# A change to a kernel

A Trainium2 kernel in raw Bass. Each change is traced through the code before it is run; then its result is given, and at the end why.

## The inputs

From the reference program:

~~~python
kernel_name = 'mk_adj_resnorm_d2_adj_r2_05a495'
~~~

The reference program's inputs, by name, type and shape:

~~~text
x: float32 [64, 128, 128]
adj: float32 [128, 128]
L0_gnn_Wg0: float32 [128, 128]
L0_gnn_bg0: float32 [128]
L0_gnn_Wg1: float32 [128, 128]
L0_gnn_bg1: float32 [128]
L0_gnn_Wih: float32 [4, 512, 128]
L0_gnn_Whh: float32 [4, 512, 128]
L0_gnn_bih: float32 [4, 512]
L0_gnn_bhh: float32 [4, 512]
L1_gnn_W1: float32 [256, 128]
L1_gnn_b1: float32 [256]
L1_gnn_g1: float32 [256]
L1_gnn_be1: float32 [256]
L1_gnn_W2: float32 [128, 256]
L1_gnn_b2: float32 [128]
L1_gnn_g2: float32 [128]
L1_gnn_be2: float32 [128]
~~~

## The kernel

This version passes the check below. Parts that the changes do not touch are left out, as marked.

~~~python
import concourse.bass as bass
from concourse import mybir
from concourse.alu_op_type import AluOpType as ALU
from contextlib import ExitStack
F32 = mybir.dt.float32
F32R = mybir.dt.float32r
ACT = mybir.ActivationFunctionType
AX = mybir.AxisListType
B, T, D = 64, 128, 128
HID = 256
HALVES = HID // D
GATES = 4
I, F, G, O = range(GATES)
SKIPS = 4
NB = 4
COLS = NB * T
SLOTS = 2
CHUNKS = B // NB
EPS = 1e-5
FUNCS = {I: ACT.Sigmoid, F: ACT.Sigmoid, G: ACT.Tanh, O: ACT.Sigmoid}
ROW_BIH, ROW_BHH = 0, SKIPS * GATES
ROW_BG0 = 2 * SKIPS * GATES
# ... lines 23 to 28 left out
NROWS = ROW_BE2 + 1
def lstm_plan(p):
    windows = T // p
    per_chunk = 8 if windows % 16 == 0 else 7
    return per_chunk, windows // (per_chunk * SLOTS)
def gates_of(step):
    return [I, G, O] if step == 0 else [I, G, F, O]
def need(engine, counter, value):
    if not (isinstance(value, int) and value <= 0):
        engine.wait_ge(counter, value)
def at_chunk(j, stage):
    c = j - stage
    return None if isinstance(c, int) and not 0 <= c < CHUNKS else c
def pipelined(engine, lag, unroll, iteration):
    first = -(-(lag + SLOTS) // unroll) * unroll
    for j in range(first):
        iteration(j, j % unroll)
    with engine.Fori(first, CHUNKS - unroll + 1, unroll) as j:
        for n in range(unroll):
            iteration(j + n, n)
    for j in range(CHUNKS, CHUNKS + lag):
        iteration(j, j % unroll)
def build(nc, x, adj, Wg0, bg0, Wg1, bg1, Wih, Whh, bih, bhh, W1, b1, g1, be1, W2, b2, g2, be2, out):
# ... lines 52 to 54 left out
    with kept:
        def sb(name, shape, dt=F32, where=kept):
            return where.enter_context(nc.sbuf_tensor(name, shape, dt))
        def sem(name):
            return kept.enter_context(nc.semaphore(name))
        H_hi = sb("H_hi", [128, T, B], F32R)
        H_lo = sb("H_lo", [128, T, B], F32R)
        ident = sb("ident", [128, 128])
# ... lines 63 to 67 left out
        bank = [kept.enter_context(nc.psum_tensor(f"bank{n}", [128, COLS], F32)) for n in range(8)]
# ... lines 69 to 78 left out
def first_gnn(nc, sb, sem, mem, bank, x_v, adj, Wg0, bg0, Wg1, bg1, Wih, Whh, bih, bhh, W1, b1, g1, be1,
# ... lines 80 to 82 left out
    NG = len(P1_GATES)
    def tile(name, shape, dt=F32):
        return sb(name, shape, dt, mem)
# ... lines 86 to 96 left out
    ones = tile("ones", [128, 128])
    agg_bias = tile("agg_bias", [128, 1, T])
    rows = tile("rows", [NROWS, D])
    w1_nat = tile("w1_nat", [128, HALVES, D])
    w2_nat = tile("w2_nat", [128, HALVES, D])
    GROUPS = [(0, 0)] + [(p, k) for p in range(1, SKIPS) for k in range(2)]
# ... lines 103 to 119 left out
    ones_made = sem("ones_made")
# ... lines 121 to 128 left out
    agg_made, agg_out = sem("agg_made"), sem("agg_out")
# ... lines 130 to 136 left out
    P_ADJ, P_ROWS, P_W, P_HAT, P_LSTM = 1, 2, 3, 4, 5
    LATE = {CHUNKS + k: (1 + 2 * k, 2 + 2 * k) for k in range(len(GROUPS) // 2)}
    def group_bank(n):
        return agg_bank if n and n % 2 == 0 else spare
    def by_gate(ap):
        return ap.rearrange("p (g d) -> p g d", g=GATES)
    with nc.Block() as block:
        @block.sync
        def _(sp):
            sp.dma_start(adj_sb[:, :], adj).then_inc(adj_in, 16)
            for k in range(SLOTS):
                sp.dma_start(xs[k][:, :, :], x_v[:, k * NB:(k + 1) * NB, :]).then_inc(x_in[k], 16)
            sp.dma_start(wg0[:, :], Wg0).then_inc(wg_in, 16)
            sp.dma_start(wg1[:, :], Wg1).then_inc(wg_in, 16)
            sp.dma_start(bg1_row[:, :], bg1.rearrange("(o d) -> o d", o=1)).then_inc(wg_in, 16)
            sp.dma_start(w1_nat[:, :, :], W1.rearrange("(n h) d -> h n d", n=HALVES)).then_inc(small_in, 16)
            sp.dma_start(w2_nat[:, :, :], W2.rearrange("o (n h) -> o n h", n=HALVES)).then_inc(small_in, 16)
            with sp.Fori(SLOTS, CHUNKS - SLOTS + 1, SLOTS) as c:
                for k in range(SLOTS):
                    sp.wait_ge(agg_made, c + (k - SLOTS + 1))
                    sp.dma_start(xs[k][:, :, :], x_v[:, bass.ds((c + k) * NB, NB), :]).then_inc(x_in[k], 16)
        @block.gpsimd
        def _(pool):
            nc.gpsimd.memset(ident[:, :], 0.0).then_inc(ident_zero, 1)
            nc.gpsimd.memset(ones[:, :], 1.0).then_inc(ones_made, 1)
            pool.wait_ge(ident_zero, 1)
            nc.gpsimd.affine_select(out=ident[:, :], in_=ident[:, :], compare_op=ALU.not_equal, fill=1.0, base=0,
                                    pattern=[[-1, 128]], channel_multiplier=1).then_inc(ident_made, 1)
        @block.tensor
        def _(pe):
            def weight_group(n):
                pe.wait_ge(w_in[n], 16)
                need(pe, prep_lo, n - 1)
                for g in range(GATES):
                    last = nc.tensor.transpose(group_bank(n)[:, g * D:(g + 1) * D], w_nat[n][:, g, :], ident[:, :])
                last.then_inc(prep_made, 1)
# ... lines 173 to 238 left out
        def _(act):
            for n, (p, k) in enumerate(GROUPS):
                if n == 1:
                    act.dma_start(rows[ROW_BIH:ROW_BHH, :], bih.rearrange("p (g h) -> (p g) h", g=GATES)).then_inc(rows_in, 16)
                    act.dma_start(rows[ROW_BHH:ROW_BG0, :], bhh.rearrange("p (g h) -> (p g) h", g=GATES)).then_inc(rows_in, 16)
                    for row, v, size in ((ROW_BG0, bg0, 1), (ROW_B1, b1, HALVES), (ROW_G1, g1, HALVES), (ROW_BE1, be1, HALVES),
                                         (ROW_B2, b2, 1), (ROW_G2, g2, 1), (ROW_BE2, be2, 1)):
                        act.dma_start(rows[row:row + size, :], v.rearrange("(n h) -> n h", n=size)).then_inc(rows_in, 16)
                act.dma_start(w_nat[n][:, :, :], (Wih, Whh)[k][p].rearrange("(g h) d -> h g d", g=GATES)).then_inc(w_in[n], 16)
            def weight_group(n):
                p, k = GROUPS[n]
                act.wait_ge(prep_made, P_LSTM + n)
                nc.scalar.copy(w_hi[p][k][:, :, :], by_gate(group_bank(n)[:, :])).then_inc(prep_hi, 1)
            def early(j):
                if j == 0:
                    act.wait_ge(dve_prep, 5)
                    nc.scalar.activation(degs[:, 6:7], degs[:, 4:5], ACT.Sqrt).then_inc(root_out, 1)
                if j == 1:
                    act.wait_ge(prep_made, P_W)
                    nc.scalar.copy(w1T[:, :, :], bank[2][:, 0:2 * D].rearrange("p (n d) -> p n d", n=HALVES))
                    nc.scalar.copy(w2T[:, :, :], bank[2][:, 2 * D:4 * D].rearrange("p (n d) -> p n d", n=HALVES)).then_inc(act_prep, 1)
                if j == 2:
                    weight_group(0)
            act.wait_ge(prep_made, P_ADJ)
            nc.scalar.copy(adjT[:, :], bank[0][:, 0:T]).then_inc(act_prep, 1)
            nc.scalar.copy(bg1_all[:, 0, :], bank[0][:, 128:256])
            nc.scalar.copy(a_normT[:, :], bank[0][:, 256:384]).then_inc(act_prep, 1)
            def iteration(j, n):
                lstm = at_chunk(j, CELL)
                if lstm is not None:
                    need(act, state_made, lstm)
                    for k, g in enumerate(P1_GATES):
                        act.wait_ge(gates_made, lstm * NG + (k + 1))
                        nc.scalar.activation(gate[g][:, :], gate_bank[g][:, :], FUNCS[g],
                                             bias=gate_bias[:, g:g + 1]).then_inc(gates_out, 1)
                c, k = at_chunk(j, H2), (n - H2) % SLOTS
                if c is not None:
                    act.wait_ge(h2_made, c + 1)
                    nc.scalar.activation(h2_hi[k][:, :], h2_bank[:, :], ACT.Relu).then_inc(h2_hi_out, 1)
                if lstm is not None:
                    act.wait_ge(cell_made, lstm + 1)
                    nc.scalar.activation(cell_tanh[:, :], cell[:, :], ACT.Tanh).then_inc(tanh_out, 1)
                c = at_chunk(j, H1)
                if c is not None:
                    act.wait_ge(pre1_out, c + 1)
                    nc.scalar.activation(h1[:, :, :], pre1[:, :, :], ACT.Relu).then_inc(h1_out, 1)
                c = at_chunk(j, AGG)
                if c is not None:
                    act.wait_ge(agg_made, c + 1)
                    nc.scalar.copy(agg[:, :], agg_bank[:, :]).then_inc(agg_out, 1)
                if isinstance(j, int):
                    early(j)
                    for n in LATE.get(j, ()):
                        weight_group(n)
            pipelined(act, CELL, SLOTS, iteration)
# ... lines 294 to 296 left out
            def step(ins):
                done[0] += 1
                ins.then_inc(dve_prep, 1)
                dve.wait_ge(dve_prep, done[0])
            def weight_group(n):
                p, k = GROUPS[n]
                dve.wait_ge(prep_hi, n + 1)
                nc.vector.tensor_tensor(w_lo[p][k][:, :, :], by_gate(group_bank(n)[:, :]), w_hi[p][k][:, :, :].bitcast(F32),
                                        ALU.subtract).then_inc(prep_lo, 1)
# ... lines 306 to 368 left out
def lstms(nc, sb, sem, mem, bank, H_hi, H_lo, gate_bias, w_hi, w_lo):
# ... lines 370 to 384 left out
    START = 2
# ... lines 386 to 392 left out
    def positions(buf, i, p, per_chunk, x, step):
        first = i * (SLOTS * per_chunk) + x * per_chunk
        grouped = buf[:, 0:T // p * p, :].rearrange("d (w s) b -> d w s b", s=p)
        return grouped[:, bass.ds(first, per_chunk), step, :]
    def earlier(i, p):
        covered, read = (SLOTS * lstm_plan(q)[0] * q for q in (p - 1, p))
        return i * (read // covered) + -(-read // covered)
    with nc.Block() as block:
        @block.gpsimd
        def _(pool):
            for counters in (gates_made, gates_out, cell_made, tanh_out, state_out, forgot, split):
                for x in range(SLOTS):
                    pool.sem_inc(counters[x], START)
        @block.tensor
        def _(pe):
            for p, per_chunk, iters, at, per in plan:
                n = per_chunk * B
                with pe.Fori(0, iters) as i:
                    if p > 2:
                        _, _, _, at0, per0 = plan[p - 3]
                        for y in range(SLOTS):
                            pe.wait_ge(state_out[y], earlier(i, p) * per0["steps"] + at0["steps"])
                    gate_no = 0
                    for step in range(p):
                        gates = gates_of(step)
                        for x in range(SLOTS):
                            pe.wait_ge(gates_out[x], i * per["gates"] + (at["gates"] + gate_no))
                            in_hi = positions(H_hi, i, p, per_chunk, x, step)
                            in_lo = positions(H_lo, i, p, per_chunk, x, step)
                            for g in gates:
                                ps = bank[x * GATES + g][:, 0:n]
                                nc.tensor.matmul(ps, w_hi[p - 1][0][:, g, :], in_hi, start=True, stop=False)
                                nc.tensor.matmul(ps, w_hi[p - 1][0][:, g, :], in_lo, start=False, stop=False)
                                last = nc.tensor.matmul(ps, w_lo[p - 1][0][:, g, :], in_hi, start=False, stop=step == 0)
                                if step == 0:
                                    last.then_inc(gates_made[x], 1)
                        if step > 0:
                            for x in range(SLOTS):
                                pe.wait_ge(state_out[x], i * per["steps"] + (at["steps"] + step))
                                for g in gates:
                                    ps = bank[x * GATES + g][:, 0:n]
                                    nc.tensor.matmul(ps, w_hi[p - 1][1][:, g, :], state_hi[x][:, 0:n], start=False, stop=False)
                                    nc.tensor.matmul(ps, w_hi[p - 1][1][:, g, :], state_lo[x][:, 0:n], start=False, stop=False)
                                    nc.tensor.matmul(ps, w_lo[p - 1][1][:, g, :], state_hi[x][:, 0:n],
                                                     start=False, stop=True).then_inc(gates_made[x], 1)
                        gate_no += len(gates)
        @block.scalar
        def _(act):
            for p, per_chunk, iters, at, per in plan:
                n = per_chunk * B
                def gate_functions(i, x, step, gate_no, which):
                    for k in which:
                        g, j = gates_of(step)[k], (p - 1) * GATES + gates_of(step)[k]
                        act.wait_ge(gates_made[x], i * per["gates"] + (at["gates"] + gate_no + k + 1))
                        nc.scalar.activation(act_sb[x][g][:, 0:n], bank[x * GATES + g][:, 0:n], FUNCS[g],
                                             bias=gate_bias[:, j:j + 1]).then_inc(gates_out[x], 1)
                def tanh_of_cell(i, x, step):
                    act.wait_ge(cell_made[x], i * per["steps"] + (at["steps"] + step + 1))
                    nc.scalar.activation(cell_tanh[x][:, 0:n], cell[x][:, 0:n], ACT.Tanh).then_inc(tanh_out[x], 1)
                with act.Fori(0, iters) as i:
                    gate_no = 0
                    for step in range(p):
                        count = len(gates_of(step))
                        for x in range(SLOTS):
                            if step == 0:
                                act.wait_ge(split[x], i * (2 * per["steps"]) + (2 * (at["steps"] - START) + START - 1))
                            gate_functions(i, x, step, gate_no, range(2))
                            if x > 0:
                                tanh_of_cell(i, x - 1, step)
                            gate_functions(i, x, step, gate_no, range(2, count))
                        tanh_of_cell(i, SLOTS - 1, step)
                        gate_no += count
        @block.vector
        def _(dve):
            base_forgot = START
            for p, per_chunk, iters, at, per in plan:
                n = per_chunk * B
                per_forgot = 2 * (p - 1)
                def cell_input(i, x, step, gate_no):
                    gate = act_sb[x]
                    dve.wait_ge(gates_out[x], i * per["gates"] + (at["gates"] + gate_no + 2))
                    target, counter = (cell[x], cell_made[x]) if step == 0 else (cell_in[x], forgot[x])
                    nc.vector.tensor_tensor(target[:, 0:n], gate[I][:, 0:n], gate[G][:, 0:n], ALU.mult).then_inc(counter, 1)
                def cell_update(i, x, step, gate_no):
                    gate = act_sb[x]
                    dve.wait_ge(gates_out[x], i * per["gates"] + (at["gates"] + gate_no + 3))
                    nc.vector.tensor_tensor(cell[x][:, 0:n], gate[F][:, 0:n], cell[x][:, 0:n], ALU.mult).then_inc(forgot[x], 1)
                    dve.wait_ge(forgot[x], i * per_forgot + (base_forgot + 2 * step))
                    nc.vector.tensor_tensor(cell[x][:, 0:n], cell[x][:, 0:n], cell_in[x][:, 0:n], ALU.add).then_inc(cell_made[x], 1)
                def new_state(i, x, step, gate_no):
                    dve.wait_ge(gates_out[x], i * per["gates"] + (at["gates"] + gate_no + len(gates_of(step))))
                    dve.wait_ge(tanh_out[x], i * per["steps"] + (at["steps"] + step + 1))
                    nc.vector.tensor_tensor(state[x][:, 0:n], act_sb[x][O][:, 0:n], cell_tanh[x][:, 0:n],
                                            ALU.mult).then_inc(split[x], 1)
                def split_state(i, x, step):
                    if step == p - 1:
                        to_hi = positions(H_hi, i, p, per_chunk, x, step)
                        to_lo = positions(H_lo, i, p, per_chunk, x, step)
                        st = state[x][:, 0:n].rearrange("p (w b) -> p w b", b=B)
                    else:
                        to_hi, to_lo, st = state_hi[x][:, 0:n], state_lo[x][:, 0:n], state[x][:, 0:n]
                    done = i * (2 * per["steps"]) + 2 * (at["steps"] - START + step) + START
                    dve.wait_ge(split[x], done + 1)
                    nc.vector.tensor_copy(to_hi, st).then_inc(split[x], 1)
                    dve.wait_ge(split[x], done + 2)
                    nc.vector.tensor_tensor(to_lo, st, to_hi.bitcast(F32), ALU.subtract).then_inc(state_out[x], 1)
                with dve.Fori(0, iters) as i:
                    gate_no = 0
                    for step in range(p):
                        for x in range(SLOTS):
                            cell_input(i, x, step, gate_no)
                            if x > 0:
                                new_state(i, x - 1, step, gate_no)
                            if step > 0:
                                cell_update(i, x, step, gate_no)
                            if x > 0:
                                split_state(i, x - 1, step)
                        new_state(i, SLOTS - 1, step, gate_no)
                        split_state(i, SLOTS - 1, step)
                        gate_no += len(gates_of(step))
                base_forgot += iters * per_forgot
def second_gnn(nc, sb, sem, mem, bank, x_v, out_v, H_hi, H_lo, ident, a_hatT, w1T, w2T, cols):
    x1 = sb("x1", [128, B, D])
    hid = [sb(f"hid{n}", [128, B * T]) for n in range(HALVES)]
    o_all = hid[0]
    RING = 4
    xr = [sb(f"xr{k}", [128, NB, D]) for k in range(SLOTS)]
    h_sum = [sb(f"h_sum{k}", [128, NB, T]) for k in range(SLOTS)]
    res = [sb(f"res{k}", [128, NB, D]) for k in range(SLOTS)]
    normed = [sb(f"normed{k}", [128, NB, D]) for k in range(RING)]
    hh = [sb(f"hh{k}", [128, HALVES, COLS]) for k in range(SLOTS)]
    agg = [hh[k][:, 0, :] for k in range(SLOTS)]
    y = h_sum
    st = [sb(f"st{k}", [128, NB, 6]) for k in range(SLOTS)]
    sums = [sb(f"sums{k}", [128, NB, 2]) for k in range(SLOTS)]
    diff, sqdiff, mean, var_sum, root, rstd, shift_row = (
        [sb(f"{n}{k}", [128, NB, 1]) for k in range(SLOTS)]
        for n in ("diff", "sqdiff", "mean", "var_sum", "root", "rstd", "shift_row"))
    eps = sb("eps", [128, 1])
    warm = sb("warm", [128, 1])
    bst = [sb(f"bst{n}", [128, CHUNKS, 6]) for n in range(3)]
    bmv = sb("bmv", [128, 3, 2])
    broot, brs, scale, mshift, shift = (sb(n, [128, 3, 1]) for n in ("broot", "brs", "scale", "mshift", "shift"))
    xr_in = [sem(f"xr_in{k}") for k in range(SLOTS)]
    stored = [sem(f"stored{k}") for k in range(RING)]
    eps_made, bn_root, bn_step, bn1_done, bn2_done = (sem(n) for n in ("eps_made", "bn_root", "bn_step", "bn1_done", "bn2_done"))
    hsum_out, hT_made, res_out = (sem(n) for n in ("hsum_out", "hT_made", "res_out"))
    x1_kept = [sem(f"x1_kept{k}") for k in range(SLOTS)]
    st_out, sums_out, sqdiff_out, var_out, root_out, rstd_out, shift_out, part_a, part_b = (
        sem(n) for n in ("st_out", "sums_out", "sqdiff_out", "var_out", "ln_root_out", "rstd_out", "shift_out", "part_a", "part_b"))
    agg_made, agg_out, hid_made, hid_out, bst_out = (sem(n) for n in ("agg2_made", "agg2_out", "hid_made", "hid_out", "bst_out"))
    hh_out, o_made, o_out, ost_out = (sem(n) for n in ("hh_out", "o_made", "o_out", "ost_out"))
    y_out, yT_made, res2_out = (sem(n) for n in ("y_out", "yT_made", "res2_out"))
    TURN, LN, LN_END, AGG, HIDDEN, STATS = range(6)
    def ln_start(dve, c, past, k):
        for b in range(NB):
            last = nc.vector.bn_stats(st[k][:, b, :], res[k][:, b, :])
        last.then_inc(st_out, 1)
        dve.wait_ge(st_out, c + (past + 1))
        nc.vector.tensor_tensor(sums[k][:, :, :], st[k][:, :, 1:3], st[k][:, :, 4:6], ALU.add)
        nc.vector.tensor_tensor(diff[k][:, :, 0], st[k][:, :, 1], st[k][:, :, 4], ALU.subtract).then_inc(sums_out, 1)
        dve.wait_ge(sums_out, c + (past + 1))
        nc.vector.tensor_scalar(mean[k][:, :, 0], sums[k][:, :, 0], 0.5, None, ALU.mult)
        nc.vector.scalar_tensor_tensor(out=sqdiff[k][:, :, 0], in0=diff[k][:, :, 0], scalar=D / 4, in1=diff[k][:, :, 0],
                                       op0=ALU.mult, op1=ALU.mult).then_inc(sqdiff_out, 1)
        dve.wait_ge(sqdiff_out, c + (past + 1))
        nc.vector.tensor_tensor(var_sum[k][:, :, 0], sqdiff[k][:, :, 0], sums[k][:, :, 1], ALU.add).then_inc(var_out, 1)
    def ln_root(act, c, past, k):
        act.wait_ge(var_out, c + (past + 1))
        nc.scalar.activation(root[k][:, :, 0], var_sum[k][:, :, 0], ACT.Sqrt, bias=eps[:, 0:1], scale=1.0 / D).then_inc(root_out, 1)
    def ln_scale(dve, c, past, k):
        dve.wait_ge(root_out, c + (past + 1))
        nc.vector.reciprocal(rstd[k][:, :, 0], root[k][:, :, 0]).then_inc(rstd_out, 1)
        dve.wait_ge(rstd_out, c + (past + 1))
        nc.vector.scalar_tensor_tensor(out=shift_row[k][:, :, 0], in0=mean[k][:, :, 0], scalar=-1.0, in1=rstd[k][:, :, 0],
                                       op0=ALU.mult, op1=ALU.mult).then_inc(shift_out, 1)
    def ln_by_act(act, c, past, k, target, batches):
        act.wait_ge(shift_out, c + (past + 1))
        for b in batches:
            last = nc.scalar.activation(target[:, b, :], res[k][:, b, :], ACT.Identity, bias=shift_row[k][:, b, :],
                                        scale=rstd[k][:, b, :])
        last.then_inc(part_a, 1)
    def ln_by_dve(k, target, batches):
        for b in batches:
            last = nc.vector.tensor_scalar(target[:, b, :], res[k][:, b, :], mean[k][:, b, 0:1], rstd[k][:, b, 0:1],
                                           ALU.subtract, ALU.mult)
        last.then_inc(part_b, 1)
    ACT1, DVE1 = range(0, 3), range(3, NB)
    ACT3, DVE3 = range(0, 3), range(3, NB)
    def batch_norm(dve, count, which, gain, bias, done):
        lo, hi = which[0], which[-1] + 1
        for n in which:
            last = nc.vector.bn_aggr(bmv[:, n, :], bst[n][:, :, :].rearrange("p c s -> p (c s)"))
        last.then_inc(bn_step, 1)
        dve.wait_ge(bn_root, count // 4 + 1)
        nc.vector.reciprocal(brs[:, lo:hi, 0], broot[:, lo:hi, 0]).then_inc(bn_step, 1)
        dve.wait_ge(bn_step, count + 2)
        nc.vector.tensor_tensor(scale[:, lo:hi, 0], brs[:, lo:hi, 0], gain, ALU.mult).then_inc(bn_step, 1)
        dve.wait_ge(bn_step, count + 3)
        nc.vector.tensor_tensor(mshift[:, lo:hi, 0], bmv[:, lo:hi, 0], scale[:, lo:hi, 0], ALU.mult).then_inc(bn_step, 1)
        dve.wait_ge(bn_step, count + 4)
        nc.vector.tensor_tensor(shift[:, lo:hi, 0], bias, mshift[:, lo:hi, 0], ALU.subtract).then_inc(done, 1)
    def columns(c):
        return bass.ds(c * COLS, COLS)
    def batches_of(c):
        return bass.ds(c * NB, NB)
    with nc.Block() as block:
        @block.sync
        def _(sp):
            def keep(c, k):
                sp.wait_ge(part_a, c + 1)
                sp.wait_ge(part_b, c + 1)
                sp.dma_start(x1[:, batches_of(c), :], normed[k][:, :, :]).then_inc(x1_kept[k], 16)
            for k in range(SLOTS):
                sp.dma_start(xr[k][:, :, :], x_v[:, k * NB:(k + 1) * NB, :]).then_inc(xr_in[k], 16)
            with sp.Fori(SLOTS, CHUNKS - SLOTS + 1, SLOTS) as c:
                for k in range(SLOTS):
                    sp.wait_ge(res_out, c + (k - SLOTS + 1))
                    sp.dma_start(xr[k][:, :, :], x_v[:, batches_of(c + k), :]).then_inc(xr_in[k], 16)
                    keep(c + (k - SLOTS), k)
            for c in range(CHUNKS - SLOTS, CHUNKS):
                keep(c, c % SLOTS)
            with sp.Fori(0, CHUNKS - RING + 1, RING) as c:
                for k in range(RING):
                    sp.wait_ge(part_a, c + (CHUNKS + k + 1))
                    sp.wait_ge(part_b, c + (CHUNKS + k + 1))
                    sp.dma_start(out_v[:, batches_of(c + k), :], normed[k][:, :, :]).then_inc(stored[k], 16)
            for k in range(RING):
                sp.wait_ge(stored[k], 16 * (CHUNKS // RING) + 16)
        @block.gpsimd
        def _(pool):
            for k in range(RING):
                pool.sem_inc(stored[k], 16)
            nc.gpsimd.memset(eps[:, :], EPS).then_inc(eps_made, 1)
            def sum_parts(c, n):
                k = n % SLOTS
                need(pool, hT_made, c + (1 - SLOTS))
                nc.gpsimd.tensor_tensor(h_sum[k][:, :, :].rearrange("p b t -> p t b"), H_hi[:, :, batches_of(c)].bitcast(F32),
                                        H_lo[:, :, batches_of(c)].bitcast(F32), ALU.add).then_inc(hsum_out, 1)
            pipelined(pool, 0, SLOTS, sum_parts)
        @block.tensor
        def _(pe):
            def first_pass(j, n):
                c, k = at_chunk(j, AGG), (n - AGG) % SLOTS
                if c is not None:
                    pe.wait_ge(part_a, c + 1)
                    pe.wait_ge(part_b, c + 1)
                    need(pe, agg_out, c + (1 - SLOTS))
                    for b in range(NB):
                        last = nc.tensor.matmul(bank[2 + k][:, b * T:(b + 1) * T], normed[k][:, b, :], a_hatT[:, :], start=True, stop=True)
                    last.then_inc(agg_made, 1)
                c, k = at_chunk(j, HIDDEN), (n - HIDDEN) % SLOTS
                if c is not None:
                    pe.wait_ge(agg_out, c + 1)
                    need(pe, hid_out, c + (1 - SLOTS))
                    for h in range(HALVES):
                        last = nc.tensor.matmul(bank[4 + 2 * k + h][:, :], w1T[:, h, :], agg[k], start=True, stop=True)
                    last.then_inc(hid_made, 1)
                c, k = at_chunk(j, TURN), (n - TURN) % SLOTS
                if c is not None:
                    pe.wait_ge(hsum_out, c + 1)
                    need(pe, res_out, c + (1 - SLOTS))
                    for b in range(NB):
                        last = nc.tensor.transpose(bank[k][:, b * D:(b + 1) * D], h_sum[k][:, b, :], ident[:, :])
                    last.then_inc(hT_made, 1)
            def second_pass(c, n):
                k = n % SLOTS
                pe.wait_ge(hh_out, c + 1)
                need(pe, o_out, c + (1 - SLOTS))
                for h in range(HALVES):
                    last = nc.tensor.matmul(bank[k][:, :], w2T[:, h, :], hh[k][:, h, :], start=h == 0, stop=h == HALVES - 1)
                last.then_inc(o_made, 1)
            def third_pass(c, n):
                k = n % SLOTS
                pe.wait_ge(y_out, c + 1)
                need(pe, res2_out, c + (1 - SLOTS))
                for b in range(NB):
                    last = nc.tensor.transpose(bank[2 + k][:, b * D:(b + 1) * D], y[k][:, b, :], ident[:, :])
                last.then_inc(yT_made, 1)
            pipelined(pe, HIDDEN, SLOTS, first_pass)
            pipelined(pe, 0, SLOTS, second_pass)
            pipelined(pe, 0, SLOTS, third_pass)
        @block.scalar
        def _(act):
            act.wait_ge(eps_made, 1)
            nc.scalar.activation(warm[:, :], eps[:, :], ACT.Sqrt)
            def first_pass(j, n):
                c, k = at_chunk(j, AGG), (n - AGG) % SLOTS
                if c is not None:
                    act.wait_ge(agg_made, c + 1)
                    nc.scalar.copy(agg[k], bank[2 + k][:, :]).then_inc(agg_out, 1)
                c, k = at_chunk(j, LN_END), (n - LN_END) % SLOTS
                if c is not None:
                    ln_by_act(act, c, 0, k, normed[k], ACT1)
                c, k = at_chunk(j, HIDDEN), (n - HIDDEN) % SLOTS
                if c is not None:
                    act.wait_ge(hid_made, c + 1)
                    for h in range(HALVES):
                        last = nc.scalar.activation(hid[h][:, columns(c)], bank[4 + 2 * k + h][:, :],
                                                    ACT.Identity, bias=cols[:, ROW_B1 + h:ROW_B1 + h + 1])
                    last.then_inc(hid_out, 1)
                c, k = at_chunk(j, LN), (n - LN) % SLOTS
                if c is not None:
                    ln_root(act, c, 0, k)
            def second_pass(c, n):
                k = n % SLOTS
                need(act, o_made, c + (1 - SLOTS))
                for h in range(HALVES):
                    last = nc.scalar.activation(hh[k][:, h, :], hid[h][:, columns(c)],
                                                ACT.Relu, bias=shift[:, h, :], scale=scale[:, h, :])
                last.then_inc(hh_out, 1)
            def third_pass(j, n):
                c, k = at_chunk(j, TURN), (n - TURN) % SLOTS
                if c is not None:
                    need(act, yT_made, c + (1 - SLOTS))
                    nc.scalar.activation(y[k][:, :, :].rearrange("p b t -> p (b t)"), o_all[:, columns(c)],
                                         ACT.Identity, bias=shift[:, 2, :], scale=scale[:, 2, :]).then_inc(y_out, 1)
                c, k, ring = at_chunk(j, LN_END), (n - LN_END) % SLOTS, (n - LN_END) % RING
                if c is not None:
                    ln_by_act(act, c, CHUNKS, k, normed[ring], ACT3)
                c, k = at_chunk(j, LN), (n - LN) % SLOTS
                if c is not None:
                    ln_root(act, c, CHUNKS, k)
            pipelined(act, HIDDEN, SLOTS, first_pass)
            act.wait_ge(bn_step, 1)
            nc.scalar.activation(broot[:, 0:2, 0], bmv[:, 0:2, 1], ACT.Sqrt, bias=eps[:, 0:1]).then_inc(bn_root, 1)
            act.wait_ge(bn1_done, 1)
            pipelined(act, 0, SLOTS, second_pass)
            act.wait_ge(bn_step, 5)
            nc.scalar.activation(broot[:, 2:3, 0], bmv[:, 2:3, 1], ACT.Sqrt, bias=eps[:, 0:1]).then_inc(bn_root, 1)
            act.wait_ge(bn2_done, 1)
            pipelined(act, LN_END, RING, third_pass)
        @block.vector
        def _(dve):
            def first_pass(j, n):
                c, k = at_chunk(j, LN), (n - LN) % SLOTS
                if c is not None:
                    dve.wait_ge(hT_made, c + 1)
                    dve.wait_ge(xr_in[k], (c - k) * (16 // SLOTS) + 16)
                    need(dve, part_a, c + (1 - SLOTS))
                    nc.vector.tensor_tensor(res[k][:, :, :], bank[k][:, :].rearrange("p (b d) -> p b d", b=NB),
                                            xr[k][:, :, :], ALU.add).then_inc(res_out, 1)
                c, k = at_chunk(j, LN_END), (n - LN_END) % SLOTS
                if c is not None:
                    need(dve, x1_kept[k], (c - k) * (16 // SLOTS))
                    need(dve, agg_made, c + (1 - SLOTS))
                    ln_scale(dve, c, 0, k)
                    ln_by_dve(k, normed[k], DVE1)
                c, k = at_chunk(j, LN), (n - LN) % SLOTS
                if c is not None:
                    dve.wait_ge(res_out, c + 1)
                    ln_start(dve, c, 0, k)
                c = at_chunk(j, STATS)
                if c is not None:
                    dve.wait_ge(hid_out, c + 1)
                    for h in range(HALVES):
                        last = nc.vector.bn_stats(bst[h][:, bass.ds(c, 1), :].rearrange("p c s -> p (c s)"), hid[h][:, columns(c)])
                    last.then_inc(bst_out, 1)
            def second_pass(c, n):
                k = n % SLOTS
                dve.wait_ge(o_made, c + 1)
                nc.vector.tensor_scalar(o_all[:, columns(c)], bank[k][:, :], cols[:, ROW_B2:ROW_B2 + 1], None, ALU.add).then_inc(o_out, 1)
                dve.wait_ge(o_out, c + 1)
                nc.vector.bn_stats(bst[2][:, bass.ds(c, 1), :].rearrange("p c s -> p (c s)"), o_all[:, columns(c)]).then_inc(ost_out, 1)
            def third_pass(j, n):
                c, k = at_chunk(j, LN), (n - LN) % SLOTS
                if c is not None:
                    dve.wait_ge(yT_made, c + 1)
                    need(dve, part_a, c + (CHUNKS + 1 - SLOTS))
                    nc.vector.tensor_tensor(res[k][:, :, :], bank[2 + k][:, :].rearrange("p (b d) -> p b d", b=NB),
                                            x1[:, batches_of(c), :], ALU.add).then_inc(res2_out, 1)
                c, k, ring = at_chunk(j, LN_END), (n - LN_END) % SLOTS, (n - LN_END) % RING
                if c is not None:
                    dve.wait_ge(stored[ring], (c - ring) * (16 // RING) + 16)
                    ln_scale(dve, c, CHUNKS, k)
                    ln_by_dve(k, normed[ring], DVE3)
                c, k = at_chunk(j, LN), (n - LN) % SLOTS
                if c is not None:
                    dve.wait_ge(res2_out, c + 1)
                    ln_start(dve, c, CHUNKS, k)
            pipelined(dve, STATS, SLOTS, first_pass)
            dve.wait_ge(bst_out, CHUNKS)
            batch_norm(dve, 0, [0, 1], cols[:, ROW_G1:ROW_G1 + 2], cols[:, ROW_BE1:ROW_BE1 + 2], bn1_done)
            pipelined(dve, 0, SLOTS, second_pass)
            dve.wait_ge(ost_out, CHUNKS)
            batch_norm(dve, 4, [2], cols[:, ROW_G2:ROW_G2 + 1], cols[:, ROW_BE2:ROW_BE2 + 1], bn2_done)
            for k in range(SLOTS):
                dve.wait_ge(x1_kept[k], 16 * (CHUNKS // SLOTS))
            pipelined(dve, LN_END, RING, third_pass)
_INS = ["x", "adj", "L0_gnn_Wg0", "L0_gnn_bg0", "L0_gnn_Wg1", "L0_gnn_bg1", "L0_gnn_Wih", "L0_gnn_Whh", "L0_gnn_bih",
        "L0_gnn_bhh", "L1_gnn_W1", "L1_gnn_b1", "L1_gnn_g1", "L1_gnn_be1", "L1_gnn_W2", "L1_gnn_b2", "L1_gnn_g2",
        "L1_gnn_be2"]
def kernel(**inputs):
# ... lines 786 to 791 left out
    for name in _INS:
        a = _np.ascontiguousarray(inputs[name])
        arrays[f"in_{name}_dram"] = a
        args.append(nc.dram_tensor(f"in_{name}_dram", a.shape, _mybir.dt.from_np(a.dtype), kind="ExternalInput").ap())
    args.append(nc.dram_tensor("out_dram", (B, T, D), _mybir.dt.float32, kind="ExternalOutput").ap())
# ... lines 797 to 800 left out
~~~

## The check

Each version is built for the chip and then run in the instruction-level simulator with its race detector on. The run must end, and the outputs must be finite and agree with the reference within bounds. A version can fail by a data race, a semaphore race, a deadlock, NaN or inf, wrong values, a read of memory that it has not written, or a refusal by the build. The simulator fills memory that was never written with NaN and refuses most reads of bytes that still belong to an earlier tile. The race detector takes semaphore waits and drains, with what follows from them, as order. Queue order serves between TensorE's matmuls and transposes, except in the row-tile case below; on another engine it does not order a compute instruction's write after an earlier compute instruction's read, whatever the distance. It also counts as data races, when nothing orders them, two engines on one PSUM bank and 32-partition quadrant, reads included; two matmuls from different row tiles of one tiling mode into one bank and quadrant; and two Pool instructions in which different Q7 cores both read or both write the same 16 partitions, the cores being counted from each operand's start partition. A wait on an engine's compute instruction covers its earlier compute instructions. Most reads of SBUF or PSUM bytes last written under another tensor's name are refused, padding included.

## Change 1, to the kernel above

~~~diff
--- before.py
+++ after.py
@@ -522,19 +522,23 @@
     normed = [sb(f"normed{k}", [128, NB, D]) for k in range(RING)]
     hh = [sb(f"hh{k}", [128, HALVES, COLS]) for k in range(SLOTS)]
     agg = [hh[k][:, 0, :] for k in range(SLOTS)]
-    y = h_sum
-    st = [sb(f"st{k}", [128, NB, 6]) for k in range(SLOTS)]
-    sums = [sb(f"sums{k}", [128, NB, 2]) for k in range(SLOTS)]
+    x1_plus = h_sum
+    st = [sb(f"st{k}", [128, NB, 6]) for k in range(RING)]
+    sums = [sb(f"sums{k}", [128, NB, 2]) for k in range(RING)]
     diff, sqdiff, mean, var_sum, root, rstd, shift_row = (
-        [sb(f"{n}{k}", [128, NB, 1]) for k in range(SLOTS)]
+        [sb(f"{n}{k}", [128, NB, 1]) for k in range(RING)]
         for n in ("diff", "sqdiff", "mean", "var_sum", "root", "rstd", "shift_row"))
     eps = sb("eps", [128, 1])
     warm = sb("warm", [128, 1])
+    ones = sb("ones2", [128, 128])
+    diag_scale, diag_shift = sb("diag_scale", [128, D]), sb("diag_shift", [128, D])
+    shift_all = sb("shift_all", [128, 1, D])
     bst = [sb(f"bst{n}", [128, CHUNKS, 6]) for n in range(3)]
     bmv = sb("bmv", [128, 3, 2])
     broot, brs, scale, mshift, shift = (sb(n, [128, 3, 1]) for n in ("broot", "brs", "scale", "mshift", "shift"))
     xr_in = [sem(f"xr_in{k}") for k in range(SLOTS)]
     stored = [sem(f"stored{k}") for k in range(RING)]
+    ones_made = sem("ones2_made")
     eps_made, bn_root, bn_step, bn1_done, bn2_done = (sem(n) for n in ("eps_made", "bn_root", "bn_step", "bn1_done", "bn2_done"))
     hsum_out, hT_made, res_out = (sem(n) for n in ("hsum_out", "hT_made", "res_out"))
     x1_kept = [sem(f"x1_kept{k}") for k in range(SLOTS)]
@@ -542,41 +546,53 @@
         sem(n) for n in ("st_out", "sums_out", "sqdiff_out", "var_out", "ln_root_out", "rstd_out", "shift_out", "part_a", "part_b"))
     agg_made, agg_out, hid_made, hid_out, bst_out = (sem(n) for n in ("agg2_made", "agg2_out", "hid_made", "hid_out", "bst_out"))
     hh_out, o_made, o_out, ost_out = (sem(n) for n in ("hh_out", "o_made", "o_out", "ost_out"))
-    y_out, yT_made, res2_out = (sem(n) for n in ("y_out", "yT_made", "res2_out"))
+    diags_made, shift_all_made, shift_all_out, plus_out, mix_made = (
+        sem(n) for n in ("diags_made", "shift_all_made", "shift_all_out", "plus_out", "mix_made"))
     TURN, LN, LN_END, AGG, HIDDEN, STATS = range(6)
-    def ln_start(dve, c, past, k):
+    MIX, START, END_DVE, END_ACT = range(4)
+    def ln_stats(dve, c, past, k, rows):
         for b in range(NB):
-            last = nc.vector.bn_stats(st[k][:, b, :], res[k][:, b, :])
+            last = nc.vector.bn_stats(st[k][:, b, :], rows(b))
         last.then_inc(st_out, 1)
+    def ln_sums(dve, c, past, k):
         dve.wait_ge(st_out, c + (past + 1))
         nc.vector.tensor_tensor(sums[k][:, :, :], st[k][:, :, 1:3], st[k][:, :, 4:6], ALU.add)
         nc.vector.tensor_tensor(diff[k][:, :, 0], st[k][:, :, 1], st[k][:, :, 4], ALU.subtract).then_inc(sums_out, 1)
+    def ln_mean(dve, c, past, k):
         dve.wait_ge(sums_out, c + (past + 1))
         nc.vector.tensor_scalar(mean[k][:, :, 0], sums[k][:, :, 0], 0.5, None, ALU.mult)
         nc.vector.scalar_tensor_tensor(out=sqdiff[k][:, :, 0], in0=diff[k][:, :, 0], scalar=D / 4, in1=diff[k][:, :, 0],
                                        op0=ALU.mult, op1=ALU.mult).then_inc(sqdiff_out, 1)
+    def ln_var(dve, c, past, k):
         dve.wait_ge(sqdiff_out, c + (past + 1))
         nc.vector.tensor_tensor(var_sum[k][:, :, 0], sqdiff[k][:, :, 0], sums[k][:, :, 1], ALU.add).then_inc(var_out, 1)
     def ln_root(act, c, past, k):
         act.wait_ge(var_out, c + (past + 1))
         nc.scalar.activation(root[k][:, :, 0], var_sum[k][:, :, 0], ACT.Sqrt, bias=eps[:, 0:1], scale=1.0 / D).then_inc(root_out, 1)
-    def ln_scale(dve, c, past, k):
+    def ln_rstd(dve, c, past, k):
         dve.wait_ge(root_out, c + (past + 1))
         nc.vector.reciprocal(rstd[k][:, :, 0], root[k][:, :, 0]).then_inc(rstd_out, 1)
+    def ln_shift(dve, c, past, k):
         dve.wait_ge(rstd_out, c + (past + 1))
         nc.vector.scalar_tensor_tensor(out=shift_row[k][:, :, 0], in0=mean[k][:, :, 0], scalar=-1.0, in1=rstd[k][:, :, 0],
                                        op0=ALU.mult, op1=ALU.mult).then_inc(shift_out, 1)
-    def ln_by_act(act, c, past, k, target, batches):
+    def ln_by_act(act, c, past, k, rows, target, batches):
         act.wait_ge(shift_out, c + (past + 1))
         for b in batches:
-            last = nc.scalar.activation(target[:, b, :], res[k][:, b, :], ACT.Identity, bias=shift_row[k][:, b, :],
+            last = nc.scalar.activation(target[:, b, :], rows(b), ACT.Identity, bias=shift_row[k][:, b, :],
                                         scale=rstd[k][:, b, :])
         last.then_inc(part_a, 1)
-    def ln_by_dve(k, target, batches):
+    def ln_by_dve(k, rows, target, batches):
         for b in batches:
-            last = nc.vector.tensor_scalar(target[:, b, :], res[k][:, b, :], mean[k][:, b, 0:1], rstd[k][:, b, 0:1],
+            last = nc.vector.tensor_scalar(target[:, b, :], rows(b), mean[k][:, b, 0:1], rstd[k][:, b, 0:1],
                                            ALU.subtract, ALU.mult)
         last.then_inc(part_b, 1)
+    def res_rows(k):
+        return lambda b: res[k][:, b, :]
+    def mix_bank(ring):
+        return bank[RING + ring]
+    def mix_rows(ring):
+        return lambda b: mix_bank(ring)[:, b * D:(b + 1) * D]
     ACT1, DVE1 = range(0, 3), range(3, NB)
     ACT3, DVE3 = range(0, 3), range(3, NB)
     def batch_norm(dve, count, which, gain, bias, done):
@@ -624,12 +640,23 @@
             for k in range(RING):
                 pool.sem_inc(stored[k], 16)
             nc.gpsimd.memset(eps[:, :], EPS).then_inc(eps_made, 1)
+            nc.gpsimd.memset(ones[:, :], 1.0).then_inc(ones_made, 1)
             def sum_parts(c, n):
                 k = n % SLOTS
                 need(pool, hT_made, c + (1 - SLOTS))
                 nc.gpsimd.tensor_tensor(h_sum[k][:, :, :].rearrange("p b t -> p t b"), H_hi[:, :, batches_of(c)].bitcast(F32),
                                         H_lo[:, :, batches_of(c)].bitcast(F32), ALU.add).then_inc(hsum_out, 1)
+            def plus_shift(c, n):
+                k = n % SLOTS
+                need(pool, mix_made, c + (1 - SLOTS))
+                nc.gpsimd.tensor_tensor(x1_plus[k][:, :, :], x1[:, batches_of(c), :],
+                                        shift_all[:, :, :].to_broadcast([128, NB, D]), ALU.add).then_inc(plus_out, 1)
             pipelined(pool, 0, SLOTS, sum_parts)
+            pool.wait_ge(hT_made, CHUNKS)
+            for k in range(SLOTS):
+                pool.wait_ge(x1_kept[k], 16 * (CHUNKS // SLOTS))
+            pool.wait_ge(shift_all_out, 1)
+            pipelined(pool, 0, SLOTS, plus_shift)
         @block.tensor
         def _(pe):
             def first_pass(j, n):
@@ -663,15 +690,20 @@
                     last = nc.tensor.matmul(bank[k][:, :], w2T[:, h, :], hh[k][:, h, :], start=h == 0, stop=h == HALVES - 1)
                 last.then_inc(o_made, 1)
             def third_pass(c, n):
-                k = n % SLOTS
-                pe.wait_ge(y_out, c + 1)
-                need(pe, res2_out, c + (1 - SLOTS))
+                ring, k = n, n % SLOTS
+                need(pe, part_a, c + (CHUNKS + 1 - RING))
+                need(pe, part_b, c + (CHUNKS + 1 - RING))
                 for b in range(NB):
-                    last = nc.tensor.transpose(bank[2 + k][:, b * D:(b + 1) * D], y[k][:, b, :], ident[:, :])
-                last.then_inc(yT_made, 1)
+                    nc.tensor.matmul(mix_rows(ring)(b), o_all[:, bass.ds(c * COLS + b * T, T)], diag_scale[:, :], start=b == 0, stop=False)
+                pe.wait_ge(plus_out, c + 1)
+                nc.tensor.matmul(mix_bank(ring)[:, :], ident[:, :], x1_plus[k][:, :, :].rearrange("p b d -> p (b d)"),
+                                 start=False, stop=True).then_inc(mix_made, 1)
             pipelined(pe, HIDDEN, SLOTS, first_pass)
             pipelined(pe, 0, SLOTS, second_pass)
-            pipelined(pe, 0, SLOTS, third_pass)
+            pe.wait_ge(ones_made, 1)
+            pe.wait_ge(diags_made, 1)
+            nc.tensor.matmul(bank[2][:, 0:D], ones[:, :], diag_shift[:, :], start=True, stop=True).then_inc(shift_all_made, 1)
+            pipelined(pe, 0, RING, third_pass)
         @block.scalar
         def _(act):
             act.wait_ge(eps_made, 1)
@@ -683,7 +715,10 @@
                     nc.scalar.copy(agg[k], bank[2 + k][:, :]).then_inc(agg_out, 1)
                 c, k = at_chunk(j, LN_END), (n - LN_END) % SLOTS
                 if c is not None:
-                    ln_by_act(act, c, 0, k, normed[k], ACT1)
+                    ln_by_act(act, c, 0, k, res_rows(k), normed[k], ACT1)
+                c, k = at_chunk(j, LN), (n - LN) % SLOTS
+                if c is not None:
+                    ln_root(act, c, 0, k)
                 c, k = at_chunk(j, HIDDEN), (n - HIDDEN) % SLOTS
                 if c is not None:
                     act.wait_ge(hid_made, c + 1)
@@ -691,9 +726,6 @@
                         last = nc.scalar.activation(hid[h][:, columns(c)], bank[4 + 2 * k + h][:, :],
                                                     ACT.Identity, bias=cols[:, ROW_B1 + h:ROW_B1 + h + 1])
                     last.then_inc(hid_out, 1)
-                c, k = at_chunk(j, LN), (n - LN) % SLOTS
-                if c is not None:
-                    ln_root(act, c, 0, k)
             def second_pass(c, n):
                 k = n % SLOTS
                 need(act, o_made, c + (1 - SLOTS))
@@ -702,17 +734,12 @@
                                                 ACT.Relu, bias=shift[:, h, :], scale=scale[:, h, :])
                 last.then_inc(hh_out, 1)
             def third_pass(j, n):
-                c, k = at_chunk(j, TURN), (n - TURN) % SLOTS
-                if c is not None:
-                    need(act, yT_made, c + (1 - SLOTS))
-                    nc.scalar.activation(y[k][:, :, :].rearrange("p b t -> p (b t)"), o_all[:, columns(c)],
-                                         ACT.Identity, bias=shift[:, 2, :], scale=scale[:, 2, :]).then_inc(y_out, 1)
-                c, k, ring = at_chunk(j, LN_END), (n - LN_END) % SLOTS, (n - LN_END) % RING
-                if c is not None:
-                    ln_by_act(act, c, CHUNKS, k, normed[ring], ACT3)
-                c, k = at_chunk(j, LN), (n - LN) % SLOTS
-                if c is not None:
-                    ln_root(act, c, CHUNKS, k)
+                c, ring = at_chunk(j, END_ACT), (n - END_ACT) % RING
+                if c is not None:
+                    ln_by_act(act, c, CHUNKS, ring, mix_rows(ring), normed[ring], ACT3)
+                c, ring = at_chunk(j, START), (n - START) % RING
+                if c is not None:
+                    ln_root(act, c, CHUNKS, ring)
             pipelined(act, HIDDEN, SLOTS, first_pass)
             act.wait_ge(bn_step, 1)
             nc.scalar.activation(broot[:, 0:2, 0], bmv[:, 0:2, 1], ACT.Sqrt, bias=eps[:, 0:1]).then_inc(bn_root, 1)
@@ -720,34 +747,44 @@
             pipelined(act, 0, SLOTS, second_pass)
             act.wait_ge(bn_step, 5)
             nc.scalar.activation(broot[:, 2:3, 0], bmv[:, 2:3, 1], ACT.Sqrt, bias=eps[:, 0:1]).then_inc(bn_root, 1)
-            act.wait_ge(bn2_done, 1)
-            pipelined(act, LN_END, RING, third_pass)
+            act.wait_ge(shift_all_made, 1)
+            nc.scalar.copy(shift_all[:, 0, :], bank[2][:, 0:D]).then_inc(shift_all_out, 1)
+            pipelined(act, END_ACT, RING, third_pass)
         @block.vector
         def _(dve):
             def first_pass(j, n):
-                c, k = at_chunk(j, LN), (n - LN) % SLOTS
-                if c is not None:
-                    dve.wait_ge(hT_made, c + 1)
-                    dve.wait_ge(xr_in[k], (c - k) * (16 // SLOTS) + 16)
-                    need(dve, part_a, c + (1 - SLOTS))
+                start, k = at_chunk(j, LN), (n - LN) % SLOTS
+                end, e = at_chunk(j, LN_END), (n - LN_END) % SLOTS
+                stats = at_chunk(j, STATS)
+                def hidden_stats(h):
+                    if stats is not None:
+                        ins = nc.vector.bn_stats(bst[h][:, bass.ds(stats, 1), :].rearrange("p c s -> p (c s)"), hid[h][:, columns(stats)])
+                        if h == HALVES - 1:
+                            ins.then_inc(bst_out, 1)
+                if stats is not None:
+                    dve.wait_ge(hid_out, stats + 1)
+                hidden_stats(0)
+                if end is not None:
+                    need(dve, x1_kept[e], (end - e) * (16 // SLOTS))
+                    need(dve, agg_made, end + (1 - SLOTS))
+                    ln_rstd(dve, end, 0, e)
+                if start is not None:
+                    dve.wait_ge(hT_made, start + 1)
+                    dve.wait_ge(xr_in[k], (start - k) * (16 // SLOTS) + 16)
+                    need(dve, part_a, start + (1 - SLOTS))
                     nc.vector.tensor_tensor(res[k][:, :, :], bank[k][:, :].rearrange("p (b d) -> p b d", b=NB),
                                             xr[k][:, :, :], ALU.add).then_inc(res_out, 1)
-                c, k = at_chunk(j, LN_END), (n - LN_END) % SLOTS
-                if c is not None:
-                    need(dve, x1_kept[k], (c - k) * (16 // SLOTS))
-                    need(dve, agg_made, c + (1 - SLOTS))
-                    ln_scale(dve, c, 0, k)
-                    ln_by_dve(k, normed[k], DVE1)
-                c, k = at_chunk(j, LN), (n - LN) % SLOTS
-                if c is not None:
-                    dve.wait_ge(res_out, c + 1)
-                    ln_start(dve, c, 0, k)
-                c = at_chunk(j, STATS)
-                if c is not None:
-                    dve.wait_ge(hid_out, c + 1)
-                    for h in range(HALVES):
-                        last = nc.vector.bn_stats(bst[h][:, bass.ds(c, 1), :].rearrange("p c s -> p (c s)"), hid[h][:, columns(c)])
-                    last.then_inc(bst_out, 1)
+                if end is not None:
+                    ln_shift(dve, end, 0, e)
+                    ln_by_dve(e, res_rows(e), normed[e], DVE1)
+                if start is not None:
+                    dve.wait_ge(res_out, start + 1)
+                    ln_stats(dve, start, 0, k, res_rows(k))
+                    ln_sums(dve, start, 0, k)
+                hidden_stats(1)
+                if start is not None:
+                    ln_mean(dve, start, 0, k)
+                    ln_var(dve, start, 0, k)
             def second_pass(c, n):
                 k = n % SLOTS
                 dve.wait_ge(o_made, c + 1)
@@ -755,30 +792,36 @@
                 dve.wait_ge(o_out, c + 1)
                 nc.vector.bn_stats(bst[2][:, bass.ds(c, 1), :].rearrange("p c s -> p (c s)"), o_all[:, columns(c)]).then_inc(ost_out, 1)
             def third_pass(j, n):
-                c, k = at_chunk(j, LN), (n - LN) % SLOTS
-                if c is not None:
-                    dve.wait_ge(yT_made, c + 1)
-                    need(dve, part_a, c + (CHUNKS + 1 - SLOTS))
-                    nc.vector.tensor_tensor(res[k][:, :, :], bank[2 + k][:, :].rearrange("p (b d) -> p b d", b=NB),
-                                            x1[:, batches_of(c), :], ALU.add).then_inc(res2_out, 1)
-                c, k, ring = at_chunk(j, LN_END), (n - LN_END) % SLOTS, (n - LN_END) % RING
-                if c is not None:
-                    dve.wait_ge(stored[ring], (c - ring) * (16 // RING) + 16)
-                    ln_scale(dve, c, CHUNKS, k)
-                    ln_by_dve(k, normed[ring], DVE3)
-                c, k = at_chunk(j, LN), (n - LN) % SLOTS
-                if c is not None:
-                    dve.wait_ge(res2_out, c + 1)
-                    ln_start(dve, c, CHUNKS, k)
+                start, k = at_chunk(j, START), (n - START) % RING
+                end, e = at_chunk(j, END_DVE), (n - END_DVE) % RING
+                if start is not None:
+                    dve.wait_ge(mix_made, start + 1)
+                    ln_stats(dve, start, CHUNKS, k, mix_rows(k))
+                if end is not None:
+                    ln_rstd(dve, end, CHUNKS, e)
+                if start is not None:
+                    ln_sums(dve, start, CHUNKS, k)
+                if end is not None:
+                    dve.wait_ge(stored[e], (end - e) * (16 // RING) + 16)
+                    ln_shift(dve, end, CHUNKS, e)
+                if start is not None:
+                    ln_mean(dve, start, CHUNKS, k)
+                if end is not None:
+                    ln_by_dve(e, mix_rows(e), normed[e], DVE3)
+                if start is not None:
+                    ln_var(dve, start, CHUNKS, k)
             pipelined(dve, STATS, SLOTS, first_pass)
             dve.wait_ge(bst_out, CHUNKS)
             batch_norm(dve, 0, [0, 1], cols[:, ROW_G1:ROW_G1 + 2], cols[:, ROW_BE1:ROW_BE1 + 2], bn1_done)
             pipelined(dve, 0, SLOTS, second_pass)
             dve.wait_ge(ost_out, CHUNKS)
             batch_norm(dve, 4, [2], cols[:, ROW_G2:ROW_G2 + 1], cols[:, ROW_BE2:ROW_BE2 + 1], bn2_done)
+            dve.wait_ge(bn2_done, 1)
+            nc.vector.tensor_scalar(diag_scale[:, :], ident[:, :], scale[:, 2, :], None, ALU.mult)
+            nc.vector.tensor_scalar(diag_shift[:, :], ident[:, :], shift[:, 2, :], None, ALU.mult).then_inc(diags_made, 1)
             for k in range(SLOTS):
                 dve.wait_ge(x1_kept[k], 16 * (CHUNKS // SLOTS))
-            pipelined(dve, LN_END, RING, third_pass)
+            pipelined(dve, END_DVE, RING, third_pass)
 _INS = ["x", "adj", "L0_gnn_Wg0", "L0_gnn_bg0", "L0_gnn_Wg1", "L0_gnn_bg1", "L0_gnn_Wih", "L0_gnn_Whh", "L0_gnn_bih",
         "L0_gnn_bhh", "L1_gnn_W1", "L1_gnn_b1", "L1_gnn_g1", "L1_gnn_be1", "L1_gnn_W2", "L1_gnn_b2", "L1_gnn_g2",
         "L1_gnn_be2"]
~~~

### Trace

1. Hunks in order.
 - Buffers: `y` becomes `x1_plus = h_sum`; `st`, `sums` and the `diff` to `shift_row` tiles go from SLOTS to RING copies; new `ones2`, `diag_scale`, `diag_shift`, `shift_all`.
 - Semaphores: `y_out`, `yT_made`, `res2_out` go; `ones2_made`, `diags_made`, `shift_all_made`, `shift_all_out`, `plus_out`, `mix_made` come.
 - LayerNorm helpers are split and take a `rows` function; `mix_bank(ring)` is bank 4 to 7.
 - Pool: a memset of `ones`, waits, and a `plus_shift` pass.
 - PE third pass: four diag matmuls and one identity matmul into bank 4+ring; one ones-matmul into bank 2.
 - ACT: `ln_root` moves before HIDDEN; the third pass is END_ACT=3 and START=1.
 - DVE: first pass interleaved; third pass is START=1 and END_DVE=2; two diag writes.

2. Space. Growth is four 512-byte tiles plus two more sets of small tiles: 2048 + 2·(96+32+112) = 2528 bytes per partition. Printed tiles: H_hi and H_lo 64 KiB, x1 32, hid 64, xr, h_sum and res 12, normed 8, hh 8, bst about 1.1. That is about 189 KiB, plus small kept tiles (some unseen), against roughly 208. Growth is small.

3. Mix arithmetic. `o_all[:, bass.ds(c * COLS + b * T, T)]` is [D, T] stationary, and `diag_scale` is [D, D] moving, so the output is [T, D] with column d scaled. Would `start=b == 0` lose b=1..3? The Trainium skill's PSUM page says first_mm clears bits over the whole 2 KiB bank and that a matmul without it overwrites where bits are clear. So b=0 clears and writes columns 0-127, and b=1..3 overwrite theirs. The identity matmul then finds all 512 columns set and adds x1_plus. `ones`.T @ `diag_shift` puts shift[d] in every row. The values agree with scale·o + shift + x1.

4. New names, writer before reader.
 - `diag_scale`, `diag_shift`: DVE writes them after `dve.wait_ge(bn2_done, 1)`, which covers `scale` and `shift`; PE waits `diags_made` 1, covering both.
 - `shift_all`: ACT writes it after `shift_all_made`; Pool waits `shift_all_out`.
 - `ones`: `ones2_made` precedes the PE read.
 - `x1`: Pool waits `x1_kept[k]` ≥ 16·8 = 128, all eight DMAs of each slot.
 - `x1_plus` under the name h_sum: `pool.wait_ge(hT_made, CHUNKS)` puts the writes after all 16 transposes. Slot reuse waits mix_made ≥ c-1, meaning mix c-2 is done.
 All Pool operands are in SBUF and start at partition 0.

5. Old users of the banks. Bank 2 was last read by ACT's agg copies, and PE waited agg_out 16 in HIDDEN. Banks 4-7 were read by ACT up to hid_out 16; PE's `diags_made` wait follows DVE's hid_out waits. Both closed.

6. DVE first pass, middle trip j=8: start 7, end 6, stats 3. `hid_out` ≥ 4 needs ACT trip 7, which needs shift_out of chunk 5, var_out of chunk 6 and agg_made of chunk 4, none of which needs a DVE trip after 7. No cycle.
 - Writing rstd[0] for chunk 6: ACT's read for chunk 4 is covered by DVE's trip-7 wait part_a ≥ 5.
 - Writing res[1] for chunk 7: `need(dve, part_a, 6)` covers ACT on chunk 5. DVE's own `ln_by_dve` on chunk 5 ran in trip 7 before `ln_stats`, whose st_out was waited in `ln_sums`.
 - var_sum[1] for chunk 7: the root_out ≥ 7 wait covers ACT up to chunk 6.
 - ACT writes root only after var_out of the same chunk, later than the reciprocal two chunks back.
 - bst[0] and bst[1]: bst_out ≥ 16 covers both reads.
 The trip closes.

7. PE third pass: first = 4, then Fori at 4, 8, 12. For c=0 the wait is 13 on part_a and part_b, already met after the first pass. For c=4 it is 17, so chunk 0 of the third pass is finished by both engines before bank 4 is rewritten; DVE's `ln_stats` read comes before its part_b. c=15 waits 28, that is chunk 11. Right.

8. normed ring: DVE waits `stored[e]` before `ln_shift`, and ACT writes only after shift_out. For chunk 4 the wait is stored[0] ≥ 32, which is the initial 16 plus the store of chunk 0. Closed for both writers.

9. Two readers of one mix bank. ACT reads `mix_bank(ring)` for b=0..2 and DVE reads it for b=3, all partitions. The skill's PSUM page counts reads against reads by two engines in one bank and quadrant as a collision, so different columns do not help. What orders them? DVE issues `ln_shift(end)` with shift_out, and only afterwards `ln_by_dve(e, mix_rows(e), ...)`. The wait on shift_out in `ln_by_act` therefore does not cover the DVE read.
 Steady trip, ACT j=10: `ln_by_act(7)`. In trip 9 ACT ran `ln_root(8)`, waiting var_out ≥ 25. DVE computed chunk 8's variance in its trip 9, where end=7 and `ln_by_dve(7)` precedes `ln_var(8)`. So that var_out covers the read. The END_ACT lag of 3 gives the order here.

10. Same question at the ends. First trips: `ln_by_act(0)` is at ACT j=3, after `ln_root(1)` at j=2, whose var_out ≥ 18 comes from DVE trip 2 after `ln_by_dve(0)`. Fine.
 Tail: ACT runs `for j in range(CHUNKS, CHUNKS + lag)`, j=16, 17, 18.
 - j=16: `ln_by_act(13)`, then `ln_root(15)` waits var_out ≥ 32. DVE trip 16 has start 15 and end 14, so `ln_by_dve(14)` is covered.
 - j=17: `ln_by_act(14)` is covered by that; start is 16, so `at_chunk` gives None and there is no `ln_root`.
 - j=18: `ln_by_act(15)` waits only `act.wait_ge(shift_out, 15 + 17)`, value 32.
 DVE trip 17 has start None and end 15: `ln_rstd`, the stored wait, `ln_shift` raising shift_out to 32, then at once `ln_by_dve` reading bank 7, columns 384-511. ACT, released by that shift_out, reads bank 7, columns 0-383. No var_out of a chunk 16 exists.

11. Could another wait close it? ACT waits on no part_b anywhere, and PE waits on it only for chunks up to 11. The DVE read carries only the part_b increment, which SP awaits. In the other direction DVE waits on nothing from ACT's `ln_by_act(15)`. The pair is unordered both ways, and both become ready at about the same moment.

12. Remaining: ring reuse of rstd and mean in the third pass. ln_rstd(4) writes rstd[0] after mix_made of chunk 5, whose PE waited part_a ≥ 18, covering ACT on chunk 0. No deadlock appears: ACT for chunk c lags DVE's variance of c+1, and PE for c+4 needs those and Pool's plus_out, which waits for mix_made of chunk c+2.

13. Weighing. Arithmetic, new operands and the ring hold. The fault is one pair, the last chunk's ACT and DVE reads of bank 7, left without the next chunk's var_out. It needs no special schedule, since no wait orders it. The forecast is a PSUM bank conflict reported as a data race near the end of the run.

Verdict before the run: it fails with a data race (chance of passing: 6 in 100).

### Result

The version was refused by the build.

~~~text
AssertionError: a register-held lhsT / LDWEIGHTS address is not supported with float32 operands
  line 660, in second_gnn: @block.tensor
  line 706, in _: pipelined(pe, 0, RING, third_pass)
  line 48, in pipelined: iteration(j + n, n)
  line 697, in third_pass: nc.tensor.matmul(mix_rows(ring)(b), o_all[:, bass.ds(c * COLS + b * T, T)], diag_scale[:, :], start=b == 0, stop=False)
~~~

## Trying a fix

The message refuses line 697: `o_all[:, bass.ds(c * COLS + b * T, T)]` is a float32 lhsT. Line 48 calls `iteration(j + n, n)` inside `Fori`, so `c` is a register there and the stationary start address is held in a register. Change 1 set this off: the old transposes took `y[k]`, at a fixed address. The operand must stay stationary, since the product also transposes it. With a float32 lhsT, the repair must supply build-time addresses. A Python loop over the 16 chunks does so without a copy or another buffer, and no other printed float32 lhsT moves with a register. Steps 9 to 11 also hold: for chunk 15, ACT and DVE read bank 7 unordered, so `ln_by_act` needs `part_b` of its own chunk, c + 17.

~~~diff
--- before.py
+++ after.py
@@ -704,5 +704,6 @@
             pe.wait_ge(diags_made, 1)
             nc.tensor.matmul(bank[2][:, 0:D], ones[:, :], diag_shift[:, :], start=True, stop=True).then_inc(shift_all_made, 1)
-            pipelined(pe, 0, RING, third_pass)
+            for c in range(CHUNKS):
+                third_pass(c, c % RING)
         @block.scalar
         def _(act):
@@ -737,4 +738,5 @@
                 c, ring = at_chunk(j, END_ACT), (n - END_ACT) % RING
                 if c is not None:
+                    act.wait_ge(part_b, c + (CHUNKS + 1))
                     ln_by_act(act, c, CHUNKS, ring, mix_rows(ring), normed[ring], ACT3)
                 c, ring = at_chunk(j, START), (n - START) % RING
~~~

Every `c` in the PE third pass is now an integer, so all 64 `o_all` slices have fixed addresses, and the order and wait values are unchanged. The new wait reaches 32 for chunk 15. DVE raises that count in trip 17 and needs nothing from ACT's `ln_by_act(15)`, so no cycle arises. Buffers do not grow. What remains is a risk in code that the refusal hid, mainly the partial-bank accumulation and the reordered first pass. Chance of passing: 85 in 100.

The patched version passed the check.

The run confirms that the two hunks together build and pass the check; no run tested either alone, and it was not run on a chip. The patch cures both faults. For chunks 0 to 14 the new `part_b` wait repeats order that `var_out` already gave; only chunk 15 gains any, and gives up the overlap of its two reads. The PE third pass gives up its Fori: 16 chunk bodies in place of 8.

## Why change 1 failed

The rule that decides the case comes from the build's message; no skill page is needed for it. A float32 stationary operand needs an address known when the kernel is built. Before the change, ScalarE and VectorE read `o_all` at register addresses, and the third pass of PE transposed `y[k][:, b, :]`, at a fixed address. The printed matmuls with register addresses, such as those on `in_hi`, have them in the moving operand.

The second fault, which no run showed by itself, has its rule in the check and in the Trainium skill's PSUM page: reads by two engines in one bank and quadrant need order between them, whatever their columns.

On a chip. The build refuses this version, so no program exists and nothing reaches a chip.

The trace in hindsight. Step 3 quoted `o_all[:, bass.ds(c * COLS + b * T, T)]` as the stationary operand and checked only shapes and accumulation. It never asked where `c` comes from or which dtype the weights have. Step 7 walked the Fori at 4, 8, 12 for semaphore values without carrying the register into the address. Step 13 then wrongly said that the new operands hold and that the fault is one pair, and so it forecast a data race where the build refused the version. The printed `pipelined`, the F32 default of `sb` and the fixed addresses of the other printed float32 stationary operands marked this one as new in kind.

The race of steps 9 to 11 was never reached in the failing version, since the build stopped first. The printed waits support it, and the patched version closes it. It belonged behind an operand check, as a second fault.

To carry over. When a change makes a buffer sliced by a loop counter the lhsT of a matmul, check whether that counter is a Python integer or a Fori register, and the operand's dtype. This build refuses a register-held lhsT address with float32.
